# Transformer layer: RMS-normed attention, layer norms, LoRA-folded gated feed-forward, two batches

A Trainium2 kernel in raw Bass, and a series of changes to it. Each change is traced through the code, then its result is given.

The kernel runs one transformer layer over two batches of 512 tokens, with one hand-synchronised instruction stream per engine. Most matrix products are formed from a high half and a low half of each fp32 operand, so `mm3` issues three matmuls per product, with the scalar engine often writing the high half and vector or gpsimd the low half. Attention works through 32 heads in 16 pairs, and the feed-forward part works through five groups of 256 columns and a rest of 96, which gives 11 down-weight chunks per batch. The sync queue loads weights and rows, PSUM banks hold the products, and normed rows go through `x1_dram` and are reloaded into `x1_rows` for the final norm. Every cross-engine order is a semaphore count such as `up_done`, `wd_used`, `ln_done` or `out_done`.

## The inputs

The reference program's inputs, by name, type and shape:

~~~text
L0_attn_hidden_states: float32 [2, 512, 512]
L0_attn_Wq: float32 [512, 4096]
L0_attn_bq: float32 [4096]
L0_attn_Wk: float32 [512, 4096]
L0_attn_bk: float32 [4096]
L0_attn_Wv: float32 [512, 4096]
L0_attn_bv: float32 [4096]
L0_attn_Wo: float32 [4096, 512]
L0_attn_bo: float32 [512]
L0_attn_gq: float32 [4096]
L0_attn_gk: float32 [4096]
L0_ffn_gate_w: float32 [1376, 512]
L0_ffn_up_w: float32 [1376, 512]
L0_ffn_down_w: float32 [512, 1376]
L0_ffn_gate_a: float32 [16, 512]
L0_ffn_gate_b: float32 [1376, 16]
L0_ffn_up_a: float32 [16, 512]
L0_ffn_up_b: float32 [1376, 16]
L0_ffn_down_a: float32 [16, 1376]
L0_ffn_down_b: float32 [512, 16]
~~~

## The kernel

This version passes the check below. Parts that the changes do not touch are left out, as marked.

~~~python
import concourse.bass as bass
from concourse import mybir
from contextlib import ExitStack
F32 = mybir.dt.float32
F32R = mybir.dt.float32r
ALU = mybir.AluOpType
ACT = mybir.ActivationFunctionType
AX = mybir.AxisListType
P = 128
NB, S, D = 2, 512, 512
HEADS, DH = 32, 128
INNER = HEADS * DH
FF, RANK = 1376, 16
KC = D // P
TC = S // P
PAIRS = HEADS // 2
W2 = 2 * DH
RMS_EPS, LN_EPS = 1e-6, 1e-5
FLOAT_MIN = -3.4028234e38
GROUPS = FF // W2
REST = FF - GROUPS * W2
FC = GROUPS * 2 + 1
FIRST = ((0, 0), (1, 0), (0, 1), (1, 1))
LK = 80
def layer_kernel(nc, xT, x, wq, wk, wv, wo, bq, bk, bv, bo, gq, gk,
                 gate_w, up_w, down_w, lora_a, lora_b, x1_dram, out):
    ctx = ExitStack()
    with ctx:
        def sem(name):
            return ctx.enter_context(nc.semaphore(name))
        O_BANK = (4, 7)
        bank = [ctx.enter_context(nc.psum_tensor(f"bank{i}", [P, 512], F32)) for i in range(8)]
        def const(name, shape):
            return ctx.enter_context(nc.sbuf_tensor(name, shape, F32))
# ... lines 35 to 53 left out
        with ExitStack() as region:
            def sa(name, shape, dt=F32):
                return region.enter_context(nc.sbuf_tensor(name, shape, dt))
# ... lines 57 to 72 left out
        with ExitStack() as region:
            def sf(name, shape, dt=F32):
                return region.enter_context(nc.sbuf_tensor(name, shape, dt))
# ... lines 76 to 93 left out
        def f(ap):
            return ap.bitcast(F32)
# ... lines 96 to 143 left out
        ln_inv = sem("ln_inv")
        ln_done = sem("ln_done")
        x1_out = [sem(f"x1_out{i}") for i in range(NB)]
        la_in = sem("la_in")
        lora_zero = sem("lora_zero")
# ... lines 149 to 152 left out
        w_eff = sem("w_eff")
        gu_hi_ready = sem("gu_hi_ready")
        gu_ready = sem("gu_ready")
        wd_in = sem("wd_in")
        x1_in = [sem(f"x1_in{i}") for i in range(4)]
        x1T_done = sem("x1T_done")
        x1T_hi_ready = sem("x1T_hi_ready")
        x1T_ready = sem("x1T_ready")
        gate_done = sem("gate_done")
        up_done = sem("up_done")
        silu_done = sem("silu_done")
        h_done = sem("h_done")
        h_hi_ready = sem("h_hi_ready")
        h_ready = sem("h_ready")
        wd_hi_ready = sem("wd_hi_ready")
        wd_ready = [sem(f"wd_ready{b}") for b in range(NB)]
        wd_used = sem("wd_used")
        down_done = sem("down_done")
        out_done = [sem(f"out_done{i}") for i in range(4)]
        USES = (2 * PAIRS + PAIRS // 2, PAIRS + PAIRS // 2)
        def use0(b, phase):
            return b * USES[0] + {"project": 0, "attend": PAIRS, "merge": 2 * PAIRS}[phase]
        def use1(b, phase):
            return b * USES[1] + {"project": 0, "merge": PAIRS}[phase]
        def free_wd(eng, n):
            if n % FC == FC - 1:
                eng.wait_ge(down_done, TC * (n // FC + 1))
            else:
                eng.wait_ge(wd_used, (FC - 1) * (n // FC) + n % FC + 1)
        def ln_root(act, k0, c):
            act.wait_ge(ln_mean, k0 + c + 1)
            nc.scalar.activation(ln_rstd[:, c:c + 1], ln_mv[:, c, 1:2], ACT.Sqrt, bias=eps[:, 1:2]).then_inc(ln_sqrt, 1)
        def roots_out(act, b):
            for c in range(TC):
                ln_root(act, TC * (NB + b), c)
                if c:
                    store_out(act, b, c - 1)
            store_out(act, b, TC - 1)
        def store_out(act, b, c):
            act.wait_ge(ln_done, TC * (NB + b) + c + 1)
            act.dma_start(out[(TC * b + c) * P:(TC * b + c + 1) * P, :], x1_rows[:, c, :]).then_inc(out_done[c], 16)
        def wd_low(eng, ops, b, j):
            rows = P if j < FC - 1 else REST
            n = FC * b + j
            eng.wait_ge(wd_hi_ready, n + 1)
            ops.tensor_tensor(wd_lo[0:rows, n % 2, :], wd[0:rows, j, :], f(wd_hi[0:rows, n % 2, :]),
                              ALU.subtract).then_inc(wd_ready[b], 1)
        def x1T_bank(n):
            return 4 + n % 2 if n < TC else n - TC
        def flat(t, part):
            half = KC * W2 // 2
            return t[:, :, :].rearrange("p k n -> p (k n)")[:, part * half:(part + 1) * half]
        block = ctx.enter_context(nc.Block())
        @block.sync
        def _(sp):
            wq_v, wk_v, wv_v, gate_v, up_v = (w.rearrange("(k p) n -> p k n", p=P)
                                              for w in (wq, wk, wv, gate_w, up_w))
            wo_v = wo.rearrange("(h p) n -> p h n", p=P)
            x1_v = x1_dram.rearrange("(c p) d -> p c d", p=P)
            def load_w(i, use, src):
                sp.wait_ge(w_ready[i], use)
                sp.dma_start(w_stage[i][:, :, :], src).then_inc(w_in[i], 16)
            def load_qk(b, p):
                load_w(0, use0(b, "project") + p, wq_v[:, :, bass.ds(p * W2, W2)])
                load_w(1, use1(b, "project") + p, wk_v[:, :, bass.ds(p * W2, W2)])
            def load_wo(b, p):
                for i, use in ((0, use0(b, "merge") + p), (1, use1(b, "merge") + p)):
                    sp.wait_ge(w_ready[i], use)
                    sp.dma_start(w_stage[i][:, :, :].rearrange("p k n -> p (k n)").rearrange("p (h n) -> p h n", h=2),
                                 wo_v[:, bass.ds(4 * p + 2 * i, 2), :]).then_inc(w_in[i], 16)
            def load_xT(b):
                sp.dma_start(slots[:, 4:8, :], xT[:, b * S:(b + 1) * S].rearrange("(k p) t -> p k t", p=P))\
                    .then_inc(x_in, 16)
            def load_gu(g, w):
                sp.dma_start(gu_stage[0][:, :, 0:w], gate_v[:, :, bass.ds(g * W2, w)]).then_inc(gu_in, 16)
                sp.dma_start(gu_stage[1][:, :, 0:w], up_v[:, :, bass.ds(g * W2, w)]).then_inc(gu_in, 16)
                for r in range(3):
                    sp.dma_start(lb_f[32 * r:32 * r + RANK, :, 0:w], lora_b[:, :, bass.ds(g * W2, w)])\
                        .then_inc(gu_in, 16)
            def load_x1(n):
                sp.dma_start(x1_rows[:, n % 4, :], x1_v[:, n, :]).then_inc(x1_in[n % 4], 16)
            load_xT(0)
            sp.dma_start(w_stage[0][:, :, :], wq_v[:, :, 0:W2]).then_inc(w_in[0], 16)
            sp.dma_start(w_stage[1][:, :, :], wk_v[:, :, 0:W2]).then_inc(w_in[1], 16)
            for dst, src in ((bq_c, bq), (bk_c, bk), (bv_c, bv), (gqk, gq), (gk_c, gk)):
                sp.dma_start(dst[:, :], src).then_inc(const_in, 16)
            for b in range(NB):
                if b:
                    load_qk(b, 0)
                with sp.Fori(1, PAIRS) as p:
                    load_qk(b, p)
                with sp.Fori(0, PAIRS) as p:
                    load_w(0, use0(b, "attend") + p, wv_v[:, :, bass.ds(p * W2, W2)])
                load_wo(b, 0)
                sp.wait_ge(pT_done, TC * HEADS * (b + 1))
                if b == 0:
                    load_xT(1)
# ... lines 250 to 252 left out
                if b == NB - 1:
# ... lines 254 to 257 left out
                    sp.wait_ge(la_ready, 2)
                    sp.wait_ge(x1_out[0], 16 * TC)
                    for n in range(TC):
                        load_x1(n)
                with sp.Fori(1, PAIRS // 2) as p:
                    load_wo(b, p)
            sp.wait_ge(gu_ready, 4)
            sp.wait_ge(lb_ready, 2)
            load_gu(1, W2)
            sp.wait_ge(merged, TC * NB)
            sp.dma_start(wd[:, 0:2 * GROUPS, :], down_w[0:GROUPS * W2, :].rearrange("(j p) n -> p j n", p=P))\
                .then_inc(wd_in, 16)
            sp.dma_start(wd[0:REST, 2 * GROUPS, :], down_w[GROUPS * W2:FF, :]).then_inc(wd_in, 16)
            with sp.Fori(2, GROUPS) as g:
                sp.wait_ge(gu_ready, 4 * g)
                load_gu(g, W2)
            sp.wait_ge(gu_ready, 4 * GROUPS)
            sp.wait_ge(lb_ready, 2 * GROUPS)
            load_gu(GROUPS, REST)
            sp.wait_ge(x1_out[1], 16 * TC)
            for n in range(TC, 2 * TC):
                sp.wait_ge(out_done[n % 4], 16)
                load_x1(n)
            for i in range(4):
                sp.wait_ge(out_done[i], 32)
        @block.gpsimd
        def _(pool):
            pool.sem_inc(sq_added, 2)
            pool.sem_inc(h_ready, 2)
            pool.memset(ident[:, :], 0.0).then_inc(ident_zero, 1)
            pool.memset(ones, 1.0).then_inc(ones_ready, 1)
            pool.memset(eps[:, 0:1], RMS_EPS).then_inc(eps_ready, 1)
            pool.memset(eps[:, 1:2], LN_EPS).then_inc(eps_ready, 1)
            pool.wait_ge(ident_zero, 1)
            pool.affine_select(out=ident[:, :], in_=ident[:, :], compare_op=ALU.not_equal, fill=1.0,
                               base=0, pattern=[[-1, P]], channel_multiplier=1).then_inc(ident_ready, 1)
            for b in range(NB):
                h0 = HEADS * b
                pool.wait_ge(xT_ready, KC * (b + 1))
                pool.memset(slots[:, 4:6, :], 0.0).then_inc(acc_zero, 1)
                if b:
                    pool.memset(ones, 1.0).then_inc(ones_ready, 1)
                pool.wait_ge(acc_zero, b + 1)
                with pool.Fori(0, PAIRS) as p:
                    for u in range(4):
                        unit = 4 * (b * PAIRS + p) + u
                        pool.wait_ge(squared, unit + 1)
                        pool.wait_ge(sq_added, unit + 2)
                        acc = slots[:, 4 + u // 2, :]
                        nc.gpsimd.tensor_tensor(acc, acc, slots[:, 6 + u % 2, :], ALU.add).then_inc(sq_added, 1)
                def k_low(h, hh):
                    pool.wait_ge(qk_hi_ready, 2 * h + 1)
                    nc.gpsimd.tensor_tensor(qk_lo[:, 1, :], ks[:, hh, :], f(qk_hi[:, 1, :]), ALU.subtract)\
                        .then_inc(k_ready, 1)
                def neg_maxima(h, e, c):
                    s = TC * e + c
                    pool.wait_ge(s_free, TC * h + c + 3)
                    nc.gpsimd.tensor_tensor(neg_max[:, s:s + 1], row_max[:, s:s + 1], neg_rq[:, c:c + 1],
                                            ALU.mult).then_inc(max_ready, 1)
                k_low(h0, 0)
                pool.wait_ge(rms_step, 4 * b + 4)
                for c in range(TC):
                    neg_maxima(h0, 0, c)
                k_low(h0 + 1, 1)
                with pool.Fori(0, PAIRS - 1) as p:
                    for e in range(2):
                        hh = 2 * p + e
                        for c in range(TC):
                            neg_maxima(h0 + hh + 1, 1 - e, c)
                            if e == 0 and c < 2:
                                pool.wait_ge(w_hi_ready[0], 2 * (use0(b, "attend") + p + 1) + c + 1)
                                op = nc.gpsimd.tensor_tensor(flat(w_lo[0], c), flat(w_stage[0], c),
                                                             f(flat(w_hi[0], c)), ALU.subtract)
                                if c == 1:
                                    op.then_inc(w_ready[0], 1)
                        k_low(h0 + hh + 2, hh + 2)
                for c in range(TC):
                    neg_maxima(h0 + HEADS - 1, 1, c)
                def oT_low(hh):
                    for e in range(2):
                        pool.wait_ge(oT_hi_ready, h0 + hh + e + 1)
                        nc.gpsimd.tensor_tensor(qk_lo[:, e, :], qs[:, hh + e, :], f(qk_hi[:, e, :]),
                                                ALU.subtract).then_inc(oT_ready, 1)
                if b == NB - 1:
                    pool.wait_ge(s_done, TC * HEADS * NB)
# ... lines 343 to 347 left out
                for c in range(TC):
                    nc.gpsimd.tensor_tensor(slots[:, c, :], slots[:, c, :], bo_rows[:, :], ALU.add)\
                        .then_inc(res_ready, 1)
                with pool.Fori(2, PAIRS) as p:
                    oT_low(2 * p)
                for c in range(TC):
                    pool.wait_ge(ln_done, TC * b + c + 1)
                    pool.dma_start(x1_dram[(TC * b + c) * P:(TC * b + c + 1) * P, :], slots[:, c, :])\
                        .then_inc(x1_out[b], 16)
            def hid_low(n, par, j, b, rows):
                pool.wait_ge(h_hi_ready, n + 1)
                nc.gpsimd.tensor_tensor(hid_lo[0:rows, j, b * S:(b + 1) * S], act_f[0:rows, par, :],
                                        f(hid_hi[0:rows, j, b * S:(b + 1) * S]), ALU.subtract).then_inc(h_ready, 1)
            for n, (j, b) in enumerate(FIRST):
                hid_low(n, n % 2, j, b, P)
            with pool.Fori(1, GROUPS) as g:
                for jj in range(2):
                    for b in range(NB):
                        hid_low(4 * g + 2 * jj + b, b, 2 * g + jj, b, P)
            for b in range(NB):
                hid_low(4 * GROUPS + b, b, 2 * GROUPS, b, REST)
            for j in range(FC):
                wd_low(pool, nc.gpsimd, 1, j)
        @block.scalar
        def _(act):
            act.sem_inc(proj_free, 4)
            act.sem_inc(o_free, 2)
            def split_xT(b):
                act.wait_ge(x_in, 16 * (b + 1))
                for k in range(KC):
                    nc.scalar.activation(xT_hi[:, k, :], slots[:, 4 + k, :], ACT.Copy).then_inc(xT_hi_ready, 1)
            def x1T_high(n):
                act.wait_ge(x1T_done, n + 1)
                nc.scalar.activation(x1T_hi[n // TC][:, :, (n % TC) * P:(n % TC + 1) * P],
                                     bank[x1T_bank(n)][:, :].rearrange("p (k t) -> p k t", k=KC), ACT.Copy)\
                    .then_inc(x1T_hi_ready, 1)
            def gu_high(g, jj, w):
                act.wait_ge(w_eff, 6 * g + 4)
                for i in range(2):
                    nc.scalar.activation(gu_hi[jj][i][:, :, 0:w], gu_stage[i][:, :, jj * P:jj * P + w], ACT.Copy)\
                        .then_inc(gu_hi_ready, 1)
            split_xT(0)
            act.wait_ge(bias_ready, 2)
            for b in range(NB):
                h0 = HEADS * b
                act.wait_ge(xT_ready, KC * (b + 1))
                with act.Fori(0, PAIRS) as p:
                    for u in range(4):
                        unit = 4 * (b * PAIRS + p) + u
                        hh = 2 * p + u % 2
                        src = bank[4 + u][:, :]
                        act.wait_ge(sq_added, unit + 1)
                        act.wait_ge(proj_done, unit + 1)
# ... lines 401 to 408 left out
                def qk_high(hh, i):
                    nc.scalar.activation(qk_hi[:, 1 - i, :], (ks, qs)[i][:, hh, :], ACT.Copy).then_inc(qk_hi_ready, 1)
                def exps(h, e, c):
                    s = TC * e + c
                    act.wait_ge(max_ready, TC * h + c + 1)
                    nc.scalar.activation(slots[:, s, :], slots[:, s, :], ACT.Exp, bias=neg_max[:, s:s + 1],
                                         scale=rq[:, c:c + 1], accum_out=row_sum[:, s:s + 1]).then_inc(exp_done, 1)
                def pT_high(h, j):
                    act.wait_ge(pT_done, TC * h + j + 1)
                    act.wait_ge(pT_used, TC * h + j + 1)
                    nc.scalar.activation(pT_hi[:, j % 2, :], bank[2 + j % 2][:, :], ACT.Copy).then_inc(pT_hi_ready, 1)
                def v_high(pair, half):
                    act.wait_ge(v_done, 2 * pair + half + 1)
                    if half == 0:
                        act.wait_ge(pT_used, TC * 2 * pair + 2)
                    nc.scalar.activation(v_hi[:, 2 * half:2 * half + 2, :],
                                         bank[5 + half][:, :].rearrange("p (c n) -> p c n", c=2),
                                         ACT.Copy).then_inc(v_hi_ready, 1)
                def store_o(h, e, hh):
                    act.wait_ge(pT_used, TC * h + TC + 2)
                    nc.scalar.activation(qs[:, hh, :], bank[O_BANK[e]][:, :], ACT.Identity,
                                         bias=bv_c[:, bass.ds(hh, 1)]).then_inc(o_free, 1)
                act.wait_ge(proj_free, 4 * PAIRS * (b + 1) + 4)
# ... lines 432 to 435 left out
                act.wait_ge(rms_sum, b + 1)
                act.wait_ge(eps_ready, 2)
                nc.scalar.activation(rms[:, :], bank[3][:, 0:2 * TC], ACT.Sqrt, bias=eps[:, 0:1], scale=1.0 / INNER)\
                    .then_inc(rms_step, 1)
                nc.scalar.activation(carrier[:, 0:1], gk_c[:, 0:1], ACT.Exp)
                v_high(PAIRS * b, 0)
                act.wait_ge(rk_spread, b + 1)
                nc.scalar.activation(rk_rows[:, :], bank[2][:, :], ACT.Copy).then_inc(rk_ready, 1)
                for c in range(TC - 1):
                    exps(h0, 0, c)
# ... lines 446 to 478 left out
                def oT_high(hh):
                    for e in range(2):
                        act.wait_ge(oT_used, (HEADS - 1) * b + hh + e + 1)
                        nc.scalar.activation(qk_hi[:, e, :], qs[:, hh + e, :], ACT.Copy).then_inc(oT_hi_ready, 1)
                act.wait_ge(o_free, HEADS * (b + 1) + 2)
                oT_high(0)
# ... lines 485 to 494 left out
                for c in range(TC):
                    ln_root(act, TC * b, c)
            def hidden(n, par, j, b, rows):
                act.wait_ge(gate_done, n + 1)
                act.wait_ge(h_ready, n + 1)
                nc.scalar.activation(act_f[0:rows, par, :], bank[4 + 2 * par][0:rows, :], ACT.Silu).then_inc(silu_done, 1)
                act.wait_ge(h_done, n + 3)
                nc.scalar.activation(hid_hi[0:rows, j, b * S:(b + 1) * S], act_f[0:rows, par, :], ACT.Copy)\
                    .then_inc(h_hi_ready, 1)
            hidden(0, 0, *FIRST[0], P)
# ... lines 505 to 507 left out
            hidden(2, 0, *FIRST[2], P)
            act.wait_ge(x1_out[1], 16 * TC)
            act.wait_ge(up_done, 3)
            gu_high(1, 0, P)
            hidden(3, 1, *FIRST[3], P)
            act.wait_ge(up_done, 4)
            gu_high(1, 1, P)
            with act.Fori(1, GROUPS - 1) as g:
                for jj in range(2):
                    for b in range(NB):
                        hidden(4 * g + 2 * jj + b, b, 2 * g + jj, b, P)
                    act.wait_ge(up_done, 4 * g + 2 * jj + 2)
                    gu_high(g + 1, jj, P)
            g = GROUPS - 1
            for b in range(NB):
                hidden(4 * g + b, b, 2 * g, b, P)
            act.wait_ge(up_done, 4 * g + 2)
            gu_high(GROUPS, 0, REST)
            for b in range(NB):
                hidden(4 * g + 2 + b, b, 2 * g + 1, b, P)
            def wd_high(b, j):
                rows = P if j < FC - 1 else REST
                n = FC * b + j
                act.wait_ge(w_eff, 6 * (j // 2) + 5 + j % 2)
                if n >= 2:
                    free_wd(act, n - 2)
                nc.scalar.activation(wd_hi[0:rows, n % 2, :], wd[0:rows, j, :], ACT.Copy).then_inc(wd_hi_ready, 1)
            wd_high(0, 0)
            wd_high(0, 1)
            for b in range(NB):
                hidden(4 * GROUPS + b, b, 2 * GROUPS, b, REST)
            for b in range(NB):
                for j in range(2 if b == 0 else 0, FC):
                    wd_high(b, j)
                    if b and j == 3:
                        roots_out(act, 0)
            roots_out(act, 1)
        @block.vector
        def _(dve):
            dve.sem_inc(s_free, 2)
            dve.sem_inc(pT_ready, 2)
            dve.sem_inc(h_done, 2)
            def w_high(i, part):
                nc.vector.tensor_copy(flat(w_hi[i], part), flat(w_stage[i], part)).then_inc(w_hi_ready[i], 1)
            def w_low(i, use, part):
                dve.wait_ge(w_hi_ready[i], 2 * use + 1 + part)
                op = nc.vector.tensor_tensor(flat(w_lo[i], part), flat(w_stage[i], part), f(flat(w_hi[i], part)),
                                             ALU.subtract)
                if part:
                    op.then_inc(w_ready[i], 1)
            def split_slab(i, use):
                dve.wait_ge(w_in[i], 16 * (use + 1))
                w_high(i, 0)
                w_high(i, 1)
                w_low(i, use, 0)
                w_low(i, use, 1)
            def split_xT(b):
                for k in range(KC):
                    dve.wait_ge(xT_hi_ready, KC * b + k + 1)
                    nc.vector.tensor_tensor(xT_lo[:, k, :], slots[:, 4 + k, :], f(xT_hi[:, k, :]), ALU.subtract)\
                        .then_inc(xT_ready, 1)
            def split_lora(t, t_f, block_lo, w, count, done):
                nc.vector.tensor_copy(t[0:LK, :, 0:w], t_f[0:LK, :, 0:w]).then_inc(done, 1)
                dve.wait_ge(done, count + 1)
                r = slice(32 * block_lo, 32 * block_lo + RANK)
                nc.vector.tensor_tensor(t[r, :, 0:w], t_f[r, :, 0:w], f(t[r, :, 0:w]), ALU.subtract).then_inc(done, 1)
            def x1T_low(n):
                dve.wait_ge(x1T_hi_ready, n + 1)
                at = slice((n % TC) * P, (n % TC + 1) * P)
                nc.vector.tensor_tensor(x1T_lo[n // TC][:, :, at],
                                        bank[x1T_bank(n)][:, :].rearrange("p (k t) -> p k t", k=KC),
                                        f(x1T_hi[n // TC][:, :, at]), ALU.subtract).then_inc(x1T_ready, 1)
            def fold_gu(g, w, first_bank):
                dve.wait_ge(gu_in, 80 * (g + 1))
                for i in range(2):
                    for half in range(2):
                        dve.wait_ge(fold_done, 6 * g + 2 * i + half + 1)
                        part = gu_stage[i][:, 2 * half:2 * half + 2, 0:w]
                        src = bank[first_bank + 2 * i + half][:, :].rearrange("p (k n) -> p k n", k=2)[:, :, 0:w]
                        nc.vector.tensor_tensor(part, src, part, ALU.add).then_inc(w_eff, 1)
            def fold_down(g, jj, rows):
                dve.wait_ge(fold_done, 6 * g + 5 + jj)
                part = wd[0:rows, bass.ds(2 * g + jj, 1), :].rearrange("p a n -> p (a n)")
                nc.vector.tensor_tensor(part, bank[jj][0:rows, :], part, ALU.add).then_inc(w_eff, 1)
            def gu_low(g, jj, w):
                for i in range(2):
                    dve.wait_ge(gu_hi_ready, 4 * g + 2 * jj + i + 1)
                    nc.vector.tensor_tensor(gu_lo[jj][i][:, :, 0:w], gu_stage[i][:, :, jj * P:jj * P + w],
                                            f(gu_hi[jj][i][:, :, 0:w]), ALU.subtract).then_inc(gu_ready, 1)
            def norm_rows(rows, n0, k0, src_bank, product, residual, loads=None):
                def add(c):
                    dve.wait_ge(product, n0 + c + 1)
                    if residual is not None:
                        dve.wait_ge(residual, n0 + c + 1)
                    else:
                        dve.wait_ge(x1_in[c], 16 * loads)
                    nc.vector.tensor_tensor(rows[:, c, :], bank[src_bank + c][:, :], rows[:, c, :], ALU.add)\
                        .then_inc(ln_sum, 1)
                def invert(c):
                    dve.wait_ge(ln_sqrt, k0 + c + 1)
                    nc.vector.reciprocal(ln_rstd[:, c:c + 1], ln_rstd[:, c:c + 1]).then_inc(ln_inv, 1)
                def apply(c):
                    dve.wait_ge(ln_inv, k0 + c + 1)
                    nc.vector.tensor_scalar(rows[:, c, :], rows[:, c, :], ln_mv[:, c, 0:1], ln_rstd[:, c:c + 1],
                                            ALU.subtract, ALU.mult).then_inc(ln_done, 1)
                add(0)
                for c in range(TC):
# ... lines 615 to 631 left out
            for b in range(NB):
# ... lines 633 to 645 left out
                def q_low(h, hh):
                    dve.wait_ge(qk_hi_ready, 2 * h + 2)
                    nc.vector.tensor_tensor(qk_lo[:, 0, :], qs[:, hh, :], f(qk_hi[:, 0, :]), ALU.subtract)\
                        .then_inc(q_ready, 1)
                q_low(h0, 0)
                dve.wait_ge(rms_step, 4 * b + 1)
                nc.vector.reciprocal(rms[:, :], rms[:, :]).then_inc(rms_step, 1)
                dve.wait_ge(rms_step, 4 * b + 2)
                nc.vector.tensor_tensor(slots[:, 5, :].rearrange("p (c t) -> p c t", c=TC),
                                        ident[:, :].rearrange("p (a t) -> p a t", a=1).broadcast_to([P, TC, P]),
                                        rms[:, TC:2 * TC].rearrange("p (c a) -> p c a", a=1).broadcast_to([P, TC, P]),
                                        ALU.mult).then_inc(rms_step, 1)
                nc.vector.tensor_scalar(neg_rq[:, :], rms[:, 0:TC], -(DH ** -0.5), None, ALU.mult)
                nc.vector.tensor_scalar(rq[:, :], rms[:, 0:TC], DH ** -0.5, None, ALU.mult).then_inc(rms_step, 1)
                def scale_scores(h, e, c):
                    s = TC * e + c
                    dve.wait_ge(s_done, TC * h + c + 1)
                    nc.vector.memset(carrier[:, s:s + 1], 0.0)
                    nc.vector.tensor_tensor_reduce(
                        out=slots[:, s, :], in0=bank[c % 2][:, :], in1=rk_rows[:, :], scale=1.0, scalar=FLOAT_MIN,
                        op0=ALU.mult, op1=ALU.max, accum_out=row_max[:, s:s + 1]).then_inc(s_free, 1)
                def normalise(h, e, half):
                    s = TC * e + 2 * half
                    dve.wait_ge(exp_done, TC * h + 2 * half + 2)
                    nc.vector.reciprocal(inv_sum[:, s:s + 2], row_sum[:, s:s + 2]).then_inc(inv_ready, 1)
                    dve.wait_ge(inv_ready, 2 * h + half + 1)
                    for c in range(2):
                        nc.vector.tensor_scalar(slots[:, s + c, :], slots[:, s + c, :], inv_sum[:, s + c:s + c + 1],
                                                None, ALU.mult).then_inc(p_ready, 1)
                def pT_low(h, j):
                    dve.wait_ge(pT_hi_ready, TC * h + j + 1)
                    nc.vector.tensor_tensor(pT_lo[:, j % 2, :], bank[2 + j % 2][:, :], f(pT_hi[:, j % 2, :]),
                                            ALU.subtract).then_inc(pT_ready, 1)
                def v_low(pair, half):
                    dve.wait_ge(v_hi_ready, 2 * pair + half + 1)
                    rows = slice(2 * half, 2 * half + 2)
                    nc.vector.tensor_tensor(v_lo[:, rows, :], bank[5 + half][:, :].rearrange("p (c n) -> p c n", c=2),
                                            f(v_hi[:, rows, :]), ALU.subtract).then_inc(v_ready, 1)
                v_low(PAIRS * b, 0)
                dve.wait_ge(rk_ready, b + 1)
                if b:
                    dve.wait_ge(x1_out[0], 16 * TC)
                for c in range(TC):
                    scale_scores(h0, 0, c)
# ... lines 690 to 744 left out
            def hidden(n, par, rows):
                dve.wait_ge(silu_done, n + 1)
                dve.wait_ge(up_done, n + 1)
                nc.vector.tensor_tensor(act_f[0:rows, par, :], bank[5 + 2 * par][0:rows, :], act_f[0:rows, par, :],
                                        ALU.mult).then_inc(h_done, 1)
            def split_lb(g, w):
                dve.wait_ge(gu_in, 80 * (g + 1))
                dve.wait_ge(fold_done, 6 * g)
                split_lora(lb, lb_f, 1, w, 2 * g, lb_ready)
# ... lines 754 to 797 left out
        def _(pe):
            pe.sem_inc(pT_used, 2)
            pe.sem_inc(oT_used, 2)
            def mm3(dst, a, b_, first, last):
                nc.tensor.matmul(dst, a[0], b_[0], start=first, stop=False)
                nc.tensor.matmul(dst, a[0], b_[1], start=False, stop=False)
                return nc.tensor.matmul(dst, a[1], b_[0], start=False, stop=last)
            def transpose_x1(n):
                if n < TC:
                    pe.wait_ge(x1_in[n], 16)
                else:
                    pe.wait_ge(ln_done, n + 1)
                rows = (x1_rows if n < TC else slots)[:, n % TC, :]
                for k in range(KC):
                    last = nc.tensor.transpose(bank[x1T_bank(n)][:, k * P:(k + 1) * P], rows[:, k * P:(k + 1) * P],
                                               ident[:, :])
                last.then_inc(x1T_done, 1)
            def fold_gu(g, w, first_bank):
                pe.wait_ge(lb_ready, 2 * g + 2)
                for i in range(2):
                    for half in range(2):
                        for k in range(2):
                            kc = 2 * half + k
                            last = nc.tensor.matmul(
                                bank[first_bank + 2 * i + half][:, k * W2:k * W2 + w],
                                la[0:LK, i, kc * P:(kc + 1) * P], lb[0:LK, i, 0:w], start=True, stop=True)
                        last.then_inc(fold_done, 1)
            def fold_down(jj, rows):
                nc.tensor.matmul(bank[jj][0:rows, :], lb[0:LK, 2, jj * P:jj * P + rows], la[0:LK, 2, :],
                                 start=True, stop=True).then_inc(fold_done, 1)
            pe.wait_ge(xT_ready, KC)
            for b in range(NB):
# ... lines 830 to 861 left out
                def scores(h, c):
                    if c == 0:
                        pe.wait_ge(k_ready, h + 1)
                        pe.wait_ge(q_ready, h + 1)
                    pe.wait_ge(s_free, TC * h + c + 1)
                    mm3(bank[c % 2][:, :], [t[:, 0, c * P:(c + 1) * P] for t in (qk_hi, qk_lo)],
                        [t[:, 1, :] for t in (qk_hi, qk_lo)], True, True).then_inc(s_done, 1)
                def transpose_p(h, e, j):
                    if j == 0:
                        pe.wait_ge(p_ready, TC * h + TC)
                    pe.wait_ge(pT_ready, TC * h + j + 1)
                    for c in range(TC):
                        last = nc.tensor.transpose(bank[2 + j % 2][:, c * P:(c + 1) * P],
                                                   slots[:, TC * e + c, j * P:(j + 1) * P], ident[:, :])
                    last.then_inc(pT_done, 1)
                def weighted(h, e, j):
                    if j == 0:
                        pe.wait_ge(o_free, h + 1)
                    pe.wait_ge(pT_ready, TC * h + j + 3)
                    cols = slice(e * DH, (e + 1) * DH)
                    mm3(bank[O_BANK[e]][:, :], (v_hi[:, j, cols], v_lo[:, j, cols]),
                        (pT_hi[:, j % 2, :], pT_lo[:, j % 2, :]), j == 0, j == TC - 1).then_inc(pT_used, 1)
                def sum_squares(i):
                    for c in range(TC):
                        last = nc.tensor.matmul(bank[3][:, TC * i + c:TC * i + c + 1],
                                                slots[:, 4 + i, c * P:(c + 1) * P], ones[:, 0:1], start=True, stop=True)
                    return last
# ... lines 889 to 898 left out
                scores(h0, 0)
                pe.wait_ge(rms_step, 4 * b + 3)
                nc.tensor.matmul(bank[2][:, :], ones, slots[:, 5, :], start=True, stop=True).then_inc(rk_spread, 1)
                scores(h0, 1)
                pe.wait_ge(proj_free, 4 * PAIRS * (b + 1) + 4)
# ... lines 904 to 911 left out
                    def more_scores(c):
                        if more:
                            scores(h + 1, c)
# ... lines 915 to 933 left out
                        def first_v():
                            pe.wait_ge(v_ready, 2 * pair + e + 1)
                            values(e, 0, use0(b, "attend") + p + 1 if e == 0 else None)
# ... lines 937 to 939 left out
                def merge_head(hh, m, first, final):
                    i, e = m // 2, m % 2
                    pe.wait_ge(oT_ready, h0 + hh + 1)
                    rhs = [t[:, 2 * e:2 * e + 2, :].rearrange("p k n -> p (k n)") for t in (w_hi[i], w_lo[i])]
                    for c in range(TC):
                        last = mm3(bank[c][:, :], [t[:, e, c * P:(c + 1) * P] for t in (qk_hi, qk_lo)], rhs, first, final)
                        if final:
                            last.then_inc(merged, 1)
                    if not final:
                        last.then_inc(oT_used, 1)
                def merge_four(p, first, final):
                    for m in range(4):
                        if m % 2 == 0:
                            pe.wait_ge(w_ready[m // 2], (use0, use1)[m // 2](b, "merge") + p + 1)
                        merge_head(4 * p + m, m, first and m == 0, final and m == 3)
# ... lines 955 to 971 left out
            def gate_up(n, par, j, jj, b, rows, between=None):
                pe.wait_ge(h_done, n + 1)
                for i in range(2):
                    if i and between:
                        between()
                    pe.wait_ge(gu_ready, 2 * j + i + 1)
                    for k in range(KC):
                        last = mm3(bank[4 + 2 * par + i][0:rows, :],
                                   (gu_hi[jj][i][:, k, 0:rows], gu_lo[jj][i][:, k, 0:rows]),
                                   (x1T_hi[b][:, k, :], x1T_lo[b][:, k, :]), k == 0, k == KC - 1)
                    last.then_inc((gate_done, up_done)[i], 1)
            pe.wait_ge(x1T_ready, TC)
            pe.wait_ge(w_eff, 4)
            def second_x1T():
                for n in range(TC, 2 * TC):
                    transpose_x1(n)
# ... lines 988 to 1000 left out
            def group(g, next_w, next_down):
                for b in range(NB):
                    gate_up(4 * g + b, b, 2 * g, 0, b, P)
                pe.wait_ge(w_eff, 6 * g + 6)
                fold_gu(g + 1, next_w, 0)
                for b in range(NB):
                    gate_up(4 * g + 2 + b, b, 2 * g + 1, 1, b, P)
                pe.wait_ge(w_eff, 6 * g + 8)
                for jj, rows in enumerate(next_down):
                    fold_down(jj, rows)
            with pe.Fori(1, GROUPS - 1) as g:
                group(g, W2, (P, P))
            group(GROUPS - 1, REST, (REST,))
            for b in range(NB):
                gate_up(4 * GROUPS + b, b, 2 * GROUPS, 0, b, REST)
            pe.wait_ge(w_eff, 6 * GROUPS + 5)
            def down(b, j, c):
                n = FC * b + j
                rows = P if j < FC - 1 else REST
                at = b * S + c * P
                last = mm3(bank[4 * b + c][:, :], (hid_hi[0:rows, j, at:at + P], hid_lo[0:rows, j, at:at + P]),
                           (wd_hi[0:rows, n % 2, :], wd_lo[0:rows, n % 2, :]), j == 0, j == FC - 1)
                if j == FC - 1:
                    last.then_inc(down_done, 1)
                return last
            def down_ready(b, j):
                pe.wait_ge(wd_ready[b], j + 1)
                pe.wait_ge(h_ready, (4 * GROUPS + b if j == FC - 1 else 4 * (FC // 2) - 1 if j > 1 else 3) + 3)
            for b in range(NB):
                if b:
                    pe.wait_ge(h_done, 4 * GROUPS + NB + 2)
                for j in range(FC - 2 if b else FC):
                    down_ready(b, j)
                    for c in range(TC):
                        last = down(b, j, c)
                    if j < FC - 1:
                        last.then_inc(wd_used, 1)
            down_ready(1, FC - 2)
            down_ready(1, FC - 1)
            for c in range(TC):
                down(1, FC - 2, c)
                down(1, FC - 1, c)
def arranged(inputs):
    import numpy as np
    i = {k.replace("L0_", ""): np.asarray(v) for k, v in inputs.items()}
    x = i["attn_hidden_states"].reshape(NB * S, D)
    def by_head(v):
        return v.reshape(HEADS, DH).T
    return {
        "xT": x.T, "x": x, "wq": i["attn_Wq"], "wk": i["attn_Wk"], "wv": i["attn_Wv"], "wo": i["attn_Wo"],
        "bq": by_head(i["attn_bq"]), "bk": by_head(i["attn_bk"]), "bv": by_head(i["attn_bv"]), "bo": i["attn_bo"],
# ... lines 1052 to 1056 left out
def kernel(**inputs):
# ... lines 1058 to 1062 left out
    for name, a in arranged(inputs).items():
        arrays[name] = np.ascontiguousarray(a)
        args.append(nc.dram_tensor(name, a.shape, mybir.dt.from_np(a.dtype), kind="ExternalInput").ap())
    args.append(nc.dram_tensor("x1_scratch", (NB * S, D), F32, kind="Internal").ap())
    args.append(nc.dram_tensor("out", (NB * S, D), F32, kind="ExternalOutput").ap())
    layer_kernel(nc, *args)
    r = run_bass_kernel_spmd(nc, [arrays], core_ids=[0])
    return r.results[0]["out"].reshape(NB, S, D)
~~~

## The check

Each version is built for the chip and then run in the instruction-level simulator with its race detector on. The run must end, and the outputs must be finite and agree with the reference within bounds. A version can fail by a data race (a PSUM bank conflict among them), a semaphore race, a deadlock, NaN or inf, wrong values, a read of memory that it has not written, or a refusal by the build. The simulator fills memory that was never written with NaN and refuses most reads of bytes that still belong to an earlier tile.

## Change 1, to the kernel above

This one passes the check and is taken as given; a later change starts from it.

~~~diff
--- before.py
+++ after.py
@@ -231,6 +231,9 @@
                         .then_inc(gu_in, 16)
             def load_x1(n):
                 sp.dma_start(x1_rows[:, n % 4, :], x1_v[:, n, :]).then_inc(x1_in[n % 4], 16)
+            def store_out(b, c):
+                sp.wait_ge(ln_done, TC * (NB + b) + c + 1)
+                sp.dma_start(out[(TC * b + c) * P:(TC * b + c + 1) * P, :], x1_rows[:, c, :]).then_inc(out_done[c], 16)
             load_xT(0)
             sp.dma_start(w_stage[0][:, :, :], wq_v[:, :, 0:W2]).then_inc(w_in[0], 16)
             sp.dma_start(w_stage[1][:, :, :], wk_v[:, :, 0:W2]).then_inc(w_in[1], 16)
~~~

## Change 2, to the kernel above

~~~diff
--- before.py
+++ after.py
@@ -539,9 +539,10 @@
             for b in range(NB):
                 for j in range(2 if b == 0 else 0, FC):
                     wd_high(b, j)
-                    if b and j == 3:
-                        roots_out(act, 0)
-            roots_out(act, 1)
+                    if b and 4 <= j < 4 + TC:
+                        ln_root(act, TC * NB, j - 4)
+            for c in range(TC):
+                ln_root(act, TC * (NB + 1), c)
         @block.vector
         def _(dve):
             dve.sem_inc(s_free, 2)
~~~

The change replaces both `roots_out` calls on the scalar engine with bare `ln_root` calls, four spread over steps 4 to 7 of batch 1's `wd_high` loop and four after it. Two things are to be checked: whether each `ln_rstd` column has been read by the first norm before the second `ln_root` overwrites it, and whether every `out_done[c]` still receives the increments that sync waits for.

`ln_root(act, TC * NB, c)` waits for `ln_mean` 9 to 12, and `ln_root(act, TC * (NB + 1), c)` waits for 13 to 16. The second set belongs to batch 1's rows, which `load_x1(4)` to `load_x1(7)` bring into `x1_rows`. Those loads stand behind `sp.wait_ge(out_done[n % 4], 16)`.

`out_done[c]` rises by 16 in `store_out`, which `roots_out` calls once per c. Its two calls supplied 16 + 16 per semaphore; the diff takes both away, and `ln_root` issues only the `Sqrt`.

Sync reaches n = 4 with `out_done[0]` at 0 and parks. `load_x1(4)` is never issued, so `x1_in[0]` keeps the 16 of `load_x1(0)`. The vector engine's `add(0)` for batch 1 waits at `16 * loads` for the second load, that is 32, and parks. `ln_mean` stays at 12, so the scalar engine parks in its last loop before any column is overwritten. `out` also loses its stores, but the run stops before any comparison.

Verdict: it deadlocks.

Result: the version deadlocked.

~~~text
DeadlockException: Deadlock detected!
simulate(): machine quiescent with 10 timeline(s) still parked — deadlock:
  The program has branches, so an instruction said to be still to come may never run.
  Core 0: SP is stuck at I-250 (DMACopy, kernel.py:233): out_done0 (Sem183) is 0 and must be >= 16. Nothing found on this core adds to it.
  Core 0: PE is stuck at I-5088 (EventSemaphore, just after kernel.py:805): barrier_Pool_Activation_PE_DVE_SP_release (Sem97) is 0 and must be >= 1. PL I-5095 (EventSemaphore) would add 4, but comes 1 instruction after I-5094, where PL is stuck.
  Core 0: DVE is stuck at I-2856 (TensorTensor, kernel.py:605): x1_in0 (Sem165) is 16 and must be >= 32. SP I-250 (DMACopy, kernel.py:233) would add 16, but SP is stuck at it.
[cut]
~~~

## Change 3, on top of change 1

~~~diff
--- before.py
+++ after.py
@@ -182,21 +182,17 @@
         def ln_root(act, k0, c):
             act.wait_ge(ln_mean, k0 + c + 1)
             nc.scalar.activation(ln_rstd[:, c:c + 1], ln_mv[:, c, 1:2], ACT.Sqrt, bias=eps[:, 1:2]).then_inc(ln_sqrt, 1)
-        def roots_out(act, b):
-            for c in range(TC):
-                ln_root(act, TC * (NB + b), c)
-                if c:
-                    store_out(act, b, c - 1)
-            store_out(act, b, TC - 1)
-        def store_out(act, b, c):
-            act.wait_ge(ln_done, TC * (NB + b) + c + 1)
-            act.dma_start(out[(TC * b + c) * P:(TC * b + c + 1) * P, :], x1_rows[:, c, :]).then_inc(out_done[c], 16)
+        def wd_buffer(n):
+            i = n % 4
+            if i < 2:
+                return wd_hi[:, i, :], wd_lo[:, i, :]
+            return [t[1][i - 2][:, :, :].rearrange("p k n -> p (k n)") for t in (gu_hi, gu_lo)]
         def wd_low(eng, ops, b, j):
             rows = P if j < FC - 1 else REST
             n = FC * b + j
             eng.wait_ge(wd_hi_ready, n + 1)
-            ops.tensor_tensor(wd_lo[0:rows, n % 2, :], wd[0:rows, j, :], f(wd_hi[0:rows, n % 2, :]),
-                              ALU.subtract).then_inc(wd_ready[b], 1)
+            hi, lo = wd_buffer(n)
+            ops.tensor_tensor(lo[0:rows, :], wd[0:rows, j, :], f(hi[0:rows, :]), ALU.subtract).then_inc(wd_ready[b], 1)
         def x1T_bank(n):
             return 4 + n % 2 if n < TC else n - TC
         def flat(t, part):
@@ -278,9 +274,13 @@
             sp.wait_ge(lb_ready, 2 * GROUPS)
             load_gu(GROUPS, REST)
             sp.wait_ge(x1_out[1], 16 * TC)
+            for c in range(TC):
+                store_out(0, c)
             for n in range(TC, 2 * TC):
                 sp.wait_ge(out_done[n % 4], 16)
                 load_x1(n)
+            for c in range(TC):
+                store_out(1, c)
             for i in range(4):
                 sp.wait_ge(out_done[i], 32)
         @block.gpsimd
@@ -532,9 +532,11 @@
                 rows = P if j < FC - 1 else REST
                 n = FC * b + j
                 act.wait_ge(w_eff, 6 * (j // 2) + 5 + j % 2)
-                if n >= 2:
-                    free_wd(act, n - 2)
-                nc.scalar.activation(wd_hi[0:rows, n % 2, :], wd[0:rows, j, :], ACT.Copy).then_inc(wd_hi_ready, 1)
+                if n >= 4:
+                    free_wd(act, n - 4)
+                elif n >= 2:
+                    act.wait_ge(up_done, 4 * GROUPS)
+                nc.scalar.activation(wd_buffer(n)[0][0:rows, :], wd[0:rows, j, :], ACT.Copy).then_inc(wd_hi_ready, 1)
             wd_high(0, 0)
             wd_high(0, 1)
             for b in range(NB):
@@ -542,9 +544,10 @@
             for b in range(NB):
                 for j in range(2 if b == 0 else 0, FC):
                     wd_high(b, j)
-                    if b and j == 3:
-                        roots_out(act, 0)
-            roots_out(act, 1)
+                    if b and 4 <= j < 4 + TC:
+                        ln_root(act, TC * NB, j - 4)
+            for c in range(TC):
+                ln_root(act, TC * (NB + 1), c)
         @block.vector
         def _(dve):
             dve.sem_inc(s_free, 2)
@@ -1022,7 +1025,7 @@
                 rows = P if j < FC - 1 else REST
                 at = b * S + c * P
                 last = mm3(bank[4 * b + c][:, :], (hid_hi[0:rows, j, at:at + P], hid_lo[0:rows, j, at:at + P]),
-                           (wd_hi[0:rows, n % 2, :], wd_lo[0:rows, n % 2, :]), j == 0, j == FC - 1)
+                           [t[0:rows, :] for t in wd_buffer(n)], j == 0, j == FC - 1)
                 if j == FC - 1:
                     last.then_inc(down_done, 1)
                 return last
~~~

The change rotates the down-weight halves through four buffers, two borrowed from `gu_hi[1]` and `gu_lo[1]`, and moves the output stores from the scalar to the sync queue. Two things are to be checked: whether every read of `gu_hi[1]` and `gu_lo[1]` by `gate_up` ends before `wd_high` and `wd_low` write them, and whether sync's stores and `load_x1` calls order each reuse of `x1_rows`.

`gate_up` reads `gu_hi[1]` and `gu_lo[1]` last at n = 18 and 19, in `group(GROUPS - 1, REST, (REST,))`; n = 20 and 21 use index 0. Call n = 19 raises `up_done` to 20 on its last matmul, and the Trainium skill's TensorE page says matmuls complete in program order. `wd_high` waits for `4 * GROUPS` = 20 at n = 2 and 3, and `wd_low` follows through `wd_hi_ready`. From n = 4, `free_wd(act, n - 4)` waits for the product that read the same buffer: `down_done` 4 at n = 14, `wd_used` 17 at n = 21, out of 10 + 9 supplied. Each write follows the last read.

`store_out(0, c)` waits for `ln_done` 9 + c and gives `out_done[c]` 16; `load_x1(4 + c)` waits for that 16, so the row has been stored before it is refilled. `store_out(1, c)` waits for 13 + c and brings the count to 32, which the closing wait needs. The first stores need `ln_root` at j = 4 to 7, whose preceding `wd_high` calls need `wd_used` up to 14, from PE, whose waits there are for `wd_ready`, `h_ready` and `h_done`, so no circle forms. The scalar engine no longer waits for `ln_done`, but `ln_mean` 13 + c needs the row of `load_x1(4 + c)`, so `ln_root` overwrites column c of `ln_rstd` only after `apply(c)` for batch 0 has read it.

Verdict: it passes the check.

Result: the version passed the check.

## Change 4, to the kernel above

~~~diff
--- before.py
+++ after.py
@@ -165,7 +165,7 @@
         h_hi_ready = sem("h_hi_ready")
         h_ready = sem("h_ready")
         wd_hi_ready = sem("wd_hi_ready")
-        wd_ready = [sem(f"wd_ready{b}") for b in range(NB)]
+        wd_ready = sem("wd_ready")
         wd_used = sem("wd_used")
         down_done = sem("down_done")
         out_done = [sem(f"out_done{i}") for i in range(4)]
@@ -196,7 +196,7 @@
             n = FC * b + j
             eng.wait_ge(wd_hi_ready, n + 1)
             ops.tensor_tensor(wd_lo[0:rows, n % 2, :], wd[0:rows, j, :], f(wd_hi[0:rows, n % 2, :]),
-                              ALU.subtract).then_inc(wd_ready[b], 1)
+                              ALU.subtract).then_inc(wd_ready, 1)
         def x1T_bank(n):
             return 4 + n % 2 if n < TC else n - TC
         def flat(t, part):
@@ -1024,7 +1024,7 @@
                     last.then_inc(down_done, 1)
                 return last
             def down_ready(b, j):
-                pe.wait_ge(wd_ready[b], j + 1)
+                pe.wait_ge(wd_ready, FC * b + j + 1)
                 pe.wait_ge(h_ready, (4 * GROUPS + b if j == FC - 1 else 4 * (FC // 2) - 1 if j > 1 else 3) + 3)
             for b in range(NB):
                 if b:
~~~

The change merges the per-batch semaphores `wd_ready[b]` into one `wd_ready`, for which `down_ready` waits at `FC * b + j + 1`. Two things are to be checked: whether batch 1's increments from gpsimd can come only after all of batch 0's, so that each count implies its own chunk of `wd_lo` is written, and whether the new threshold equals the chunk's position in the combined count.

gpsimd calls `wd_low(pool, nc.gpsimd, 1, j)`, so its increments are batch 1's; batch 0's subtracts are not in its stream and run on the vector engine, in lines left out. In `wd_low` each engine waits only for `wd_hi_ready` at n + 1: 11 for batch 0's last chunk (n = 10), 12 for batch 1's first (n = 11). The scalar engine gives the twelfth after `free_wd(act, 9)`, that is `wd_used` at 10. PE gives that after its matmuls on chunk 9, so its wait for chunk 10 can still be open. No line makes gpsimd's subtract for n = 11 wait for the vector engine's for n = 10.

The threshold `FC * b + j + 1` gives 11 for batch 0's j = 10 and 12 for batch 1's j = 0, which is the position only if the increments arrive in that order. With `wd_ready` at 10, gpsimd's increment can be the eleventh. PE's wait for 11 then passes while `wd_lo[0:96, 0, :]` is still being written, and `down(0, 10, c)` reads it. The same count can be met by either of two unordered increments, which is a semaphore race.

Verdict: it fails with a semaphore race.

Result: the version failed with a semaphore race.

~~~text
SemaphoreRace: Pool (I-743) increments semaphore 179:wd_ready from 11 to 12 and is not ordered after PE (I-4928)'s wait for it >= 11, which can be met by DVE (I-2825) (incremented it to 11) and also by this update: on hardware the wait may pass after either.
~~~
